# A change to a kernel

A Trainium2 kernel in raw Bass. Each change is traced through the code before it is run; then its result is given, and at the end why.

## The kernel

This version passes the check below. Parts that the changes do not touch are left out, as marked.

~~~python
from contextlib import ExitStack
import concourse.bass as bass
from concourse import mybir
ALU = mybir.AluOpType
ACT = mybir.ActivationFunctionType
AX = mybir.AxisListType
F32 = mybir.dt.float32
BF16 = mybir.dt.bfloat16
F16 = mybir.dt.float16
F8 = mybir.dt.float8e4
I32 = mybir.dt.int32
U32 = mybir.dt.uint32
U8 = mybir.dt.uint8
RMAX = bass.bass_isa.ReduceOp.max
ds = bass.ds
P = 128
F8_ONE = 56
EPS = 1e-5
SHIFT = 64.0
# ... lines 20 to 25 stand in the diff
        self.eng, self.sem, self.base, self.n = eng, sem, base, 0
    def then(self, ins):
        ins.then_inc(self.sem, 1)
        self.n += 1
    def wait(self):
        self.eng.wait_ge(self.sem, self.base + self.n)
def over(ap, shape, axis):
    return ap.unsqueeze(axis).to_broadcast(shape)
def build(nc, x, adj_t, g0_w, g0_b, g0_a, gate_w, gate_b, w1, w2, w3, g1_wt, g1_b,
          router_wt, router_b, f_w1, f_b1, f_w2, f_b2, out):
    N, D = x.shape
    NB = N // P
    E0, _, H0 = w1.shape
    E1 = router_wt.shape[1]
    H1 = f_w1.shape[1] // E1
    HC0 = H0 // P
    TOP = 2
    TILES = N * TOP // P + E0
    ROWS = TILES * P
    EH1 = E1 * H1
    KC1 = EH1 // P
# ... lines 47 to 54 stand in the diff
        def ps(name, shape, dt, ctx=whole):
            return ctx.enter_context(nc.psum_tensor(name, shape, dt))
        def sem(name):
            return whole.enter_context(nc.semaphore(name))
        equal_one = sb("equal_one", [P, NB, N], U8)
# ... lines 60 to 73 stand in the diff
            v.then(dve.reciprocal(t, root))
            v.wait()
            v.then(dve.tensor_tensor(t, t, var, ALU.mult))
            v.wait()
            v.then(dve.tensor_tensor(t, t, root, ALU.add))
            v.wait()
            v.then(dve.reciprocal(r, t))
            v.wait()
            v.then(dve.tensor_scalar(r, r, 2.0, None, ALU.mult))
        def row_norms(dve, v, var_ready, root_ready, arrived=None):
            Q = NB // 4
            for q in range(4):
                if arrived:
                    dve.wait_ge(arrived[q], 16)
                with dve.Fori(0, Q) as c:
                    dve.bn_stats(stats[:, ds(c + q * Q, 1), :], xs[:, ds(c + q * Q, 1), :]).then_inc(v.sem, 1)
            v.n += NB
            v.wait()
# ... lines 92 to 94 left out
            v.wait()
            v.then(dve.tensor_scalar(mean[:, :], mean[:, :], 0.5, None, ALU.mult))
            v.then(dve.tensor_tensor(tmp[2][:, :], tmp[2][:, :], tmp[2][:, :], ALU.mult))
            v.wait()
            v.then(dve.scalar_tensor_tensor(out=tmp[3][:, :], in0=tmp[2][:, :], scalar=D / 4.0, in1=tmp[3][:, :],
                                            op0=ALU.mult, op1=ALU.add))
            v.wait()
            dve.tensor_scalar(tmp[0][:, :], tmp[3][:, :], 1.0 / D, EPS, ALU.mult, ALU.add).then_inc(var_ready, 1)
            dve.wait_ge(root_ready, 1)
            inverse_root(dve, v, rstd[:, :], tmp[0][:, :], tmp[1][:, :], tmp[2][:, :])
            v.wait()
        attend_ctx = ExitStack()
        parts = sb("parts", [P, NB, V3], BF16, attend_ctx)
        with ExitStack() as ctx:
            G = 4
# ... lines 110 to 116 stand in the diff
            ha = sb("ha", [P, G, D], F32, ctx)
            values = sb("values", [P, NB, PART], F32, ctx)
            score = sb("score", [P, NB], F32, ctx)
            hsum = sb("hsum", [P, NB], F32, ctx)
            top = sb("top", [P, 2], F32, ctx)
            ps_t = ps("ps_t", [P, 2, G * P], F32, ctx)
            ps_v = ps("ps_v", [P, 2, G * D], F32, ctx)
            x_in = [sem(f"x_in{i}") for i in range(4)]
            w_in, zeroed, cleared = sem("w_in"), sem("zeroed"), sem("cleared")
            ids_ready, ids_zero = sem("ids_ready"), sem("ids_zero")
            v_a, var_ready, root_ready = sem("v_a"), sem("var_ready"), sem("root_ready")
            xn_ready, xt_ready, xt_copied = sem("xn_ready"), sem("xt_ready"), sem("xt_copied")
            val_ready, val_copied, hb_ready, h_ready = sem("val_ready"), sem("val_copied"), sem("hb_ready"), sem("h_ready")
            h_free = sem("h_free")
            local_top, all_top, weight_ready, high_ready, mid_ready = sem("local_top"), sem("all_top"), sem("weight_ready"), sem("high_ready"), sem("mid_ready")
            bias_ready = sem("bias_ready")
            with nc.Block() as block:
                @block.sync
                def _(sp):
                    q = NB // 4
                    for i in range(4):
                        sp.dma_start(xs[:, i * q:(i + 1) * q, :],
                                     x[i * q * P:(i + 1) * q * P, :].rearrange("(c p) d -> p c d", p=P)).then_inc(x_in[i], 16)
# ... lines 140 to 153 stand in the diff
                @block.scalar
                def _(act):
                    act.dma_start(w_sb[:, :], g0_w).then_inc(w_in, 16)
                    act.dma_start(b_bc[:, :], g0_b.partition_broadcast(P)).then_inc(w_in, 16)
# ... lines 158 to 164 stand in the diff
                        for k in range(2):
                            g = i * 2 + k
                            act.wait_ge(xt_ready, g + 1)
                            act.activation(xnt[:, k, :], ps_t[:, k, :], ACT.Copy).then_inc(xt_copied, 1)
                            act.wait_ge(val_ready, g + 1)
                            act.activation(values[:, ds(g * G, G), 0:D],
                                           ps_v[:, k, :].rearrange("p (c d) -> p c d", c=G), ACT.Copy).then_inc(val_copied, 1)
                            act.wait_ge(hb_ready, g + 1)
                            act.activation(h[:, k, :, :], h[:, k, :, :], ACT.Tanh).then_inc(h_ready, 1)
                    act.wait_ge(bias_ready, 1)
                    act.activation(values[:, :, D], score[:, :], ACT.Exp, bias=top[:, 0:1]).then_inc(weight_ready, 1)
                    act.wait_ge(high_ready, 1)
                    act.activation(parts[:, :, 0:PART], values[:, :, :], ACT.Copy).then_inc(high_ready, 1)
                    act.wait_ge(mid_ready, 1)
                    act.activation(parts[:, :, PART:2 * PART], values[:, :, :], ACT.Copy).then_inc(mid_ready, 1)
                    act.wait_ge(cleared, 16)
# ... lines 181 to 187 stand in the diff
                            pe.wait_ge(xn_ready, g + 1)
                            for c in range(G):
                                t = pe.transpose(ps_t[:, k, c * P:(c + 1) * P], xn[:, k, c, :], ident[:, :])
                            t.then_inc(xt_ready, 1)
                            pe.wait_ge(xt_copied, g + 1)
                            for c in range(G):
                                m = pe.matmul(ps_v[:, k, c * D:(c + 1) * D], xnt[:, k, c * P:(c + 1) * P], w_sb[:, :],
                                              start=True, stop=True)
                            m.then_inc(val_ready, 1)
                @block.vector
                def _(dve):
                    v = Steps(dve, v_a)
                    dve.memset(zeros[:, :], 0.0).then_inc(zeroed, 1)
                    row_norms(dve, v, var_ready, root_ready, x_in)
                    base = v.n
                    dve.wait_ge(w_in, 48)
                    STEPS = 1
                    with dve.Fori(0, NB // G // 2) as i:
                        for k in range(2):
# ... lines 207 to 213 left out
                            dve.tensor_tensor(h[:, k, :, :], values[:, ds(g * G, G), 0:D],
                                              over(b_bc[:, :], [P, G, D], 1), ALU.add).then_inc(hb_ready, 1)
                            dve.wait_ge(h_ready, g + 1)
# ... lines 217 to 219 left out
                            dve.wait_ge(v_a, g * STEPS + (base + 1))
                            dve.tensor_reduce(score[:, ds(g * G, G)], ha[:, :, :], AX.X, ALU.add).then_inc(h_free, 1)
# ... lines 222 to 225 left out
                    dve.tensor_scalar(top[:, 0:1], top[:, 1:2], -1.0, SHIFT, ALU.mult, ALU.add).then_inc(bias_ready, 1)
                    dve.wait_ge(weight_ready, 1)
                    v.then(dve.tensor_scalar(hsum[:, :], hsum[:, :], 0.0, None, ALU.not_equal))
                    v.wait()
                    v.then(dve.tensor_tensor(values[:, :, D], values[:, :, D], hsum[:, :], ALU.mult))
                    v.wait()
                    dve.wait_ge(val_copied, NB // G)
                    dve.tensor_tensor(values[:, :, 0:D], values[:, :, 0:D],
                                      values[:, :, D:PART].to_broadcast([P, NB, D]), ALU.mult).then_inc(high_ready, 1)
# ... lines 235 to 238 left out
        with ExitStack() as ctx:
# ... lines 240 to 248 left out
            UN = 6
            NH = 2 * NB
            with nc.Block() as block:
# ... lines 252 to 256 left out
                def _(sp):
                    for j in range(NST):
                        load(sp, j, j % NST, None)
                    with sp.Fori(0, NH // NST - 1) as i:
                        for s in range(NST):
                            load(sp, i * NST + (s + NST), s, i * NST + (s + 1))
                    for j in range(NH // NST * NST, NH):
                        load(sp, j, j % NST, j - NST + 1)
                @block.tensor
                def _(pe):
                    with pe.Fori(0, NB // 2) as i:
                        for k in range(2):
                            b = i * 2 + k
                            pe.wait_ge(mask_ready, b * 2 + 2)
                            pe.wait_ge(agg_free, b + 1)
                            pe.ldweights(ident16[:, :], tile_position=(0, 0))
                            for c in range(NB):
                                m = pe.matmul(ps_a[:, k, 0:V3], mask[k][:, c * P:(c + 1) * P].bitcast(F8), parts[:, c, :],
                                              start=(c == 0), stop=(c == NB - 1))
                            m.then_inc(agg_ready, 1)
                @block.vector
                def _(dve):
# ... lines 279 to 285 left out
                    def finish(b, k, n):
# ... lines 287 to 294 left out
                        row = xs[:, ds(b, 1), :].rearrange("p a d -> p (a d)")
# ... lines 296 to 314 left out
                def _(pool):
                    pool.wait_ge(agg_ready, NB)
                @block.scalar
                def _(act):
                    act.wait_ge(agg_ready, NB)
        attend_ctx.close()
# ... lines 321 to 326 stand in the diff
            gb = sb("gb", [P, E0], F32, ctx)
            falling = sb("falling", [P, E0], F32, ctx)
            tile_edge = sb("tile_edge", [P, NB], F32, ctx)
            tile_no = sb("tile_no", [1, TILES], F32, ctx)
            logit = sb("logit", [P, NB, E0], F32, ctx)
# ... lines 332 to 337 left out
            best = [sb(f"best{k}", [P, NB], F32, ctx) for k in range(TOP)]
# ... lines 339 to 345 left out
            texp = sb("texp", [1, TILES], F32, ctx)
            ps_t = ps("ps_t2", [P, 2, G * P], F32, ctx)
            ps_l = ps("ps_l", [P, NB * E0], F32, ctx)
            ps_rank = ps("ps_rank", [P, E0 * NB], F32, ctx)
            ps_count = ps("ps_count", [P, E0 * NB], F32, ctx)
# ... lines 351 to 357 stand in the diff
                    sp.dma_start(gw[:, :], gate_w).then_inc(gate_in, 16)
                    sp.dma_start(gb[:, :], gate_b.partition_broadcast(P)).then_inc(gate_in, 16)
                @block.gpsimd
                def _(pool):
                    exact = dict(allow_small_or_imprecise_dtypes=True)
                    pool.iota(falling[:, :], pattern=[[-1, E0]], base=E0, channel_multiplier=0, **exact).then_inc(iotas, 1)
                    pool.iota(tile_edge[:, :], pattern=[[P, NB]], base=0, channel_multiplier=0, **exact).then_inc(iotas, 1)
                    pool.iota(tile_no[:, :], pattern=[[1, TILES]], base=0, channel_multiplier=0, **exact).then_inc(iotas, 1)
                    pool.memset(keep[:, :, :], 1.0).then_inc(iotas, 1)
# ... lines 367 to 378 stand in the diff
                    act.activation(tmp[1][:, :], tmp[0][:, :], ACT.Sqrt).then_inc(root_ready, 1)
                    with act.Fori(0, NB // G // 2) as i:
                        for k in range(2):
                            act.wait_ge(xt_ready, i * 2 + (k + 1))
                            act.activation(xnt[:, k, :], ps_t[:, k, :], ACT.Copy).then_inc(xt_copied, 1)
                    act.wait_ge(gap_ready, 1)
                    act.activation(gates[:, 1, :], tmp[0][:, :], ACT.Exp).then_inc(ratio_ready, 1)
                @block.tensor
                def _(pe):
                    pe.wait_ge(gate_in, 32)
                    for g in range(NB // G):
                        k = g % 2
                        pe.wait_ge(xn_ready, g + 1)
                        for c in range(G):
                            t = pe.transpose(ps_t[:, k, c * P:(c + 1) * P], xn[:, g * G + c, :], ident[:, :])
                        t.then_inc(xt_ready, 1)
                        pe.wait_ge(xt_copied, g + 1)
                        for c in range(G):
                            b = g * G + c
# ... lines 398 to 403 stand in the diff
                    pe.matmul(ps_count[:, :], ones16[:, :], rhs, start=True, stop=True).then_inc(count_ready, 1)
                @block.vector
                def _(dve):
                    v = Steps(dve, v_c)
                    row_norms(dve, v, var_ready, root_ready)
                    with dve.Fori(0, NB // G) as g:
                        for c in range(G):
                            b = g * G + c
                            n = dve.tensor_scalar(xn[:, ds(b, 1), :].rearrange("p a d -> p (a d)"),
                                                  xs[:, ds(b, 1), :].rearrange("p a d -> p (a d)"),
# ... lines 414 to 420 stand in the diff
                                             over(gb[:, :], S3, 1), ALU.add))
                    v.wait()
                    for k in range(TOP):
                        v.then(dve.tensor_reduce(best[k][:, :], logit[:, :, :], AX.X, ALU.max))
                        v.wait()
                        v.then(dve.tensor_tensor(pick[:, :, :], logit[:, :, :], over(best[k][:, :], S3, 2), ALU.is_ge))
                        v.wait()
                        v.then(dve.tensor_tensor(pick[:, :, :], pick[:, :, :], over(falling[:, :], S3, 1), ALU.mult))
                        v.wait()
                        v.then(dve.tensor_reduce(which[:, :], pick[:, :, :], AX.X, ALU.max))
                        v.wait()
                        v.then(dve.tensor_tensor(hot[k][:, :, :], over(falling[:, :], S3, 1), over(which[:, :], S3, 2), ALU.is_equal))
                        v.wait()
                        if k == 0:
                            v.then(dve.scalar_tensor_tensor(out=logit[:, :, :], in0=hot[0][:, :, :], scalar=TOPK_LOW,
                                                            in1=logit[:, :, :], op0=ALU.mult, op1=ALU.add))
                            v.wait()
                    dve.tensor_tensor(both[:, :, :].rearrange("p e b -> p b e"), hot[0][:, :, :], hot[1][:, :, :], ALU.add)\
                       .then_inc(both_ready, 1)
                    dve.tensor_tensor(tmp[0][:, :], best[1][:, :], best[0][:, :], ALU.subtract).then_inc(gap_ready, 1)
                    dve.wait_ge(ratio_ready, 1)
                    v.then(dve.tensor_scalar(tmp[1][:, :], gates[:, 1, :], 1.0, None, ALU.add))
                    v.wait()
                    v.then(dve.reciprocal(gates[:, 0, :], tmp[1][:, :]))
                    v.wait()
                    v.then(dve.tensor_tensor(gates[:, 1, :], gates[:, 1, :], gates[:, 0, :], ALU.mult))
                    dve.wait_ge(count_ready, 1)
                    v.then(dve.tensor_tensor_scan(upto[:, :, :].rearrange("p e b -> p (e b)"), keep[:, :, :].rearrange("p e b -> p (e b)"),
                                                  ps_count[:, :], 0.0, ALU.mult, ALU.add))
                    v.wait()
                    v.then(dve.tensor_tensor(over_edge[:, :, :], upto[:, :, NB - 1:NB].to_broadcast([P, E0, NB]),
                                             over(tile_edge[:, :], [P, E0, NB], 1), ALU.is_gt))
                    v.wait()
# ... lines 454 to 456 left out
                    v.wait()
                    v.then(dve.tensor_tensor_scan(cum[:, :], ones_e[:, :], ntiles[:, :], 0.0, ALU.mult, ALU.add))
                    v.wait()
                    v.then(dve.tensor_tensor(first_row[:, :], cum[:, :], ntiles[:, :], ALU.subtract))
                    v.wait()
# ... lines 462 to 464 left out
                    v.wait()
                    v.then(dve.tensor_tensor(place[:, :, :], place[:, :, :], over(first_row[:, :], [P, E0, NB], 2), ALU.add))
                    v.wait()
                    for k in range(TOP):
                        v.then(dve.tensor_tensor(pick[:, :, :], hot[k][:, :, :], place[:, :, :].rearrange("p e b -> p b e"), ALU.mult))
# ... lines 470 to 476 stand in the diff
                    v.then(dve.tensor_reduce(texp[:, :], past[:, :, :], AX.X, ALU.add))
# ... lines 478 to 507 stand in the diff
                for s in range(UN):
                    step(s, s, s)
                with eng.Fori(1, TILES // UN) as i:
                    for j in range(UN):
# ... lines 512 to 617 stand in the diff
            with nc.Block() as block:
# ... lines 619 to 631 stand in the diff
                    act.activation(tmp[1][:, :], tmp[0][:, :], ACT.Sqrt).then_inc(root_ready, 1)
                    Q = NB // 4
                    for q in range(4):
                        c = slice(q * Q, (q + 1) * Q)
                        act.wait_ge(xn_ready, (q + 1) * Q)
                        act.activation(parts2[:, c, 0:D], xn[:, c, :], ACT.Copy).then_inc(high_ready, 1)
                @block.vector
# ... lines 639 to 649 stand in the diff
                    v.wait()
                    base = v.n
# ... lines 652 to 661 left out
                    for q in range(4):
                        c = slice(q * Q, (q + 1) * Q)
                        dve.wait_ge(high_ready, q + 1)
                        v.then(dve.tensor_tensor(parts2[:, c, D:2 * D], xn[:, c, :], parts2[:, c, 0:D], ALU.subtract))
        with ExitStack() as ctx:
# ... lines 667 to 686 left out
            xn = sb("xn3", [P, 2, 2, D], F16, ctx)
# ... lines 688 to 711 left out
            stored = [sem(f"stored_m{i}") for i in range(2)]
# ... lines 713 to 723 left out
            def runs(known, lag):
                return known is None or 0 <= known - lag < NB
            def has(known, lag, before):
                return known is None or known - lag >= before
            with nc.Block() as block:
                @block.sync
                def _(sp):
                    for n in wide:
                        sp.dma_start(raw[n][:, :], source[n]).then_inc(w_in, 16)
                    sp.dma_start(rb[:, :], router_b.partition_broadcast(P)).then_inc(w_in, 16)
                    sp.dma_start(fb1[:, :], f_b1).then_inc(w_in, 16)
                    def step(u, k, known):
                        if runs(known, 3):
                            sp.wait_ge(fin_ready, u - 2)
                            sp.dma_start(out.rearrange("(b p) d -> b p d", p=P)[ds(u - 3, 1), :, :].rearrange("b p d -> p (b d)"),
                                         fin[:, 1 - k, :]).then_inc(stored[1 - k], 16)
                    in_steps(sp, step)
                    sp.wait_ge(stored[0], NB // 2 * 16)
                    sp.wait_ge(stored[1], NB // 2 * 16)
                @block.gpsimd
                def _(pool):
# ... lines 745 to 751 left out
                    pool.affine_select(out=flat, in_=flat, compare_op=ALU.is_ge, fill=0.0, base=0,
                                       pattern=[[1, EH1]], channel_multiplier=-H1).then_inc(const_ready, 1)
                    pool.wait_ge(const_ready, 3)
                    pool.affine_select(out=flat, in_=flat, compare_op=ALU.is_gt, fill=0.0, base=H1,
                                       pattern=[[-1, EH1]], channel_multiplier=H1).then_inc(const_ready, 1)
# ... lines 757 to 765 left out
                def _(act):
# ... lines 767 to 807 left out
                def _(pe):
                    THREE = ((0, 0), (0, 1), (1, 0))
# ... lines 810 to 885 left out
                def _(dve):
# ... lines 887 to 892 left out
                    def step(u, k, known):
# ... lines 894 to 924 left out
                        if runs(known, 1):
                            row = xs[:, ds(u - 1, 1), :].rearrange("p a d -> p (a d)")
# ... lines 927 to 962 left out
                    def stored_upto(u, k, known):
                        if known is not None:
                            return (known - 3) // 2 * 16
                        return (u - k) * 8 + (k - 3) // 2 * 16
# ... lines 967 to 992 left out
        args.append(nc.dram_tensor(name, v.shape, mybir.dt.from_np(v.dtype), kind="ExternalInput").ap())
# ... lines 994 to 997 left out
~~~

## The check

Each version is built for the chip and then run in the instruction-level simulator with its race detector on. The run must end, and the outputs must be finite and agree with the reference within bounds. A version can fail by a data race, a semaphore race, a deadlock, NaN or inf, wrong values, a read of memory that it has not written, or a refusal by the build. The simulator fills memory that was never written with NaN and refuses most reads of bytes that still belong to an earlier tile. The race detector takes semaphore waits and drains, with what follows from them, as order. Queue order serves between TensorE's matmuls and transposes, except in the row-tile case below; on another engine it does not order a compute instruction's write after an earlier compute instruction's read, whatever the distance. It also counts as data races, when nothing orders them, two engines on one PSUM bank and 32-partition quadrant, reads included; two matmuls from different row tiles of one tiling mode into one bank and quadrant; and two Pool instructions in which different Q7 cores both read or both write the same 16 partitions, the cores being counted from each operand's start partition. A wait on an engine's compute instruction covers its earlier compute instructions. Most reads of SBUF or PSUM bytes last written under another tensor's name are refused, padding included.

## Change 1, to the kernel above

~~~diff
--- before.py
+++ after.py
@@ -20,6 +20,7 @@
 S_X = 4096.0
 S_W = 256.0
 S_H = 64.0
+S_E = 16.0
 NEVER = 2.0 ** 100
 class Steps:
     def __init__(self, eng, sem, base=0):
@@ -47,8 +48,9 @@
     V3 = 3 * (D + 1)
     V2 = 2 * D + 1
     PART = D + 1
-    sorted_x = nc.dram_tensor("sorted_x", (ROWS, D), F32).ap()
-    sorted_y = nc.dram_tensor("sorted_y", (ROWS, D), F32).ap()
+    ROW = 2 * D + 4
+    sorted_x = nc.dram_tensor("sorted_x", (ROWS, ROW), F16).ap()
+    expert_rows = nc.dram_tensor("expert_rows", (1 + TOP * N, D), F32).ap()
     with ExitStack() as whole:
         def sb(name, shape, dt, ctx=whole):
             return ctx.enter_context(nc.sbuf_tensor(name, shape, dt))
@@ -60,14 +62,13 @@
         xs = sb("xs", [P, NB, D], F32)
         ident = sb("ident", [P, P], F32)
         ident16 = sb("ident16", [P, P], F16)
-        before = sb("before", [P, P], BF16)
-        ones16 = sb("ones16", [P, P], BF16)
         stats = sb("stats", [P, NB, 6], F32)
         mean = sb("mean", [P, NB], F32)
         rstd = sb("rstd", [P, NB], F32)
         tmp = [sb(f"tmp{i}", [P, NB], F32) for i in range(4)]
         pos = sb("pos", [P, TOP, NB], U32)
         gates = sb("gates", [P, TOP, NB], F32)
+        row_ids = sb("row_ids", [P, TOP, NB], U32)
         tile_w12 = sb("tile_w12", [1, TILES], I32)
         tile_w3 = sb("tile_w3", [1, TILES], I32)
         def inverse_root(dve, v, r, var, root, t):
@@ -110,7 +111,7 @@
             w_sb = sb("w_sb", [P, D], F32, ctx)
             b_bc = sb("b_bc", [P, D], F32, ctx)
             a_bc = sb("a_bc", [P, D], F32, ctx)
-            zeros = sb("zeros", [P, D], F32, ctx)
+            zeros = sb("zeros", [P, ROW], F16, ctx)
             xn = sb("xn", [P, 2, G, D], F32, ctx)
             xnt = sb("xnt", [P, 2, G * P], F32, ctx)
             h = sb("h", [P, 2, G, D], F32, ctx)
@@ -140,14 +141,10 @@
                 @block.gpsimd
                 def _(pool):
                     pool.memset(ident[:, :], 0.0).then_inc(ids_zero, 1)
-                    pool.memset(before[:, :], 1.0).then_inc(ids_zero, 1)
-                    pool.memset(ones16[:, :], 1.0).then_inc(ids_zero, 1)
-                    pool.wait_ge(ids_zero, 3)
+                    pool.wait_ge(ids_zero, 1)
                     pool.affine_select(out=ident[:, :], in_=ident[:, :], compare_op=ALU.not_equal, fill=1.0,
                                        base=0, pattern=[[-1, P]], channel_multiplier=1).then_inc(ids_ready, 1)
-                    pool.affine_select(out=before[:, :], in_=before[:, :], compare_op=ALU.is_gt, fill=0.0,
-                                       base=0, pattern=[[1, P]], channel_multiplier=-1).then_inc(ids_ready, 1)
-                    pool.wait_ge(ids_ready, 2)
+                    pool.wait_ge(ids_ready, 1)
                     pool.tensor_copy(ident16[:, :], ident[:, :]).then_inc(ids_ready, 1)
                     pool.wait_ge(local_top, 1)
                     pool.partition_all_reduce(top[:, 1:2], top[:, 0:1], P, RMAX).then_inc(all_top, 1)
@@ -158,7 +155,7 @@
                     act.dma_start(a_bc[:, :], g0_a.rearrange("d a -> (a d)").partition_broadcast(P)).then_inc(w_in, 16)
                     act.wait_ge(zeroed, 1)
                     act.dma_start(sorted_x.rearrange("(t p) d -> p t d", p=P),
-                                  over(zeros[:, :], [P, TILES, D], 1)).then_inc(cleared, 16)
+                                  over(zeros[:, :], [P, TILES, ROW], 1)).then_inc(cleared, 16)
                     act.wait_ge(var_ready, 1)
                     act.activation(tmp[1][:, :], tmp[0][:, :], ACT.Sqrt).then_inc(root_ready, 1)
                     with act.Fori(0, NB // G // 2) as i:
@@ -181,7 +178,7 @@
                 @block.tensor
                 def _(pe):
                     pe.wait_ge(w_in, 48)
-                    pe.wait_ge(ids_ready, 3)
+                    pe.wait_ge(ids_ready, 2)
                     with pe.Fori(0, NB // G // 2) as i:
                         for k in range(2):
                             g = i * 2 + k
@@ -321,6 +318,8 @@
         with ExitStack() as ctx:
             G = 4
             TOPK_LOW = -3e38
+            before = sb("before", [P, P], BF16, ctx)
+            ones16 = sb("ones16", [P, P], BF16, ctx)
             xn = sb("xn_rows", [P, NB, D], F32, ctx)
             xnt = sb("xnt_r", [P, 2, G * P], F32, ctx)
             gw = sb("gw", [P, E0], F32, ctx)
@@ -351,7 +350,7 @@
             v_c, var_ready, root_ready = sem("v_c"), sem("var_ready2"), sem("root_ready2")
             gate_in, xn_ready, xt_ready, xt_copied = sem("gate_in"), sem("xn_ready2"), sem("xt_ready2"), sem("xt_copied2")
             iotas, logit_ready, gap_ready, ratio_ready = sem("iotas"), sem("logit_ready"), sem("gap_ready"), sem("ratio_ready")
-            both_ready, count_ready, pos_ready, scattered = sem("both_ready"), sem("count_ready"), sem("pos_ready"), sem("scattered")
+            both_ready, count_ready = sem("both_ready"), sem("count_ready")
             with nc.Block() as block:
                 @block.sync
                 def _(sp):
@@ -367,12 +366,14 @@
                     pool.memset(ones_e[:, :], 1.0).then_inc(iotas, 1)
                     pool.wait_ge(iotas, 5)
                     pool.memset(keep[:, :, 0:1], 0.0).then_inc(iotas, 1)
-                    pool.wait_ge(pos_ready, 2)
-                    for c in range(NB):
-                        for k in range(TOP):
-                            pool.indirect_dma_start(out=sorted_x, out_offset=bass.IndirectOffsetOnAxis(ap=pos[:, k, c:c + 1], axis=0),
-                                                    in_=xn[:, c, :], in_offset=None).then_inc(scattered, 16)
-                    pool.wait_ge(scattered, 16 * TOP * NB)
+                    pool.memset(before[:, :], 1.0).then_inc(iotas, 1)
+                    pool.memset(ones16[:, :], 1.0).then_inc(iotas, 1)
+                    pool.wait_ge(iotas, 8)
+                    pool.affine_select(out=before[:, :], in_=before[:, :], compare_op=ALU.is_gt, fill=0.0,
+                                       base=0, pattern=[[1, P]], channel_multiplier=-1).then_inc(iotas, 1)
+                    pool.iota(row_ids[:, :, :].rearrange("p k b -> p (k b)"), pattern=[[P, TOP * NB]], base=1,
+                              channel_multiplier=1).then_inc(iotas, 1)
+                    pool.wait_ge(iotas, 10)
                 @block.scalar
                 def _(act):
                     act.wait_ge(var_ready, 1)
@@ -398,6 +399,7 @@
                             m = pe.matmul(ps_l[:, b * E0:(b + 1) * E0], xnt[:, k, c * P:(c + 1) * P], gw[:, :],
                                           start=True, stop=True)
                         m.then_inc(logit_ready, 1)
+                    pe.wait_ge(iotas, 10)
                     pe.wait_ge(both_ready, 1)
                     rhs = both[:, :, :].rearrange("p e b -> p (e b)")
                     pe.matmul(ps_rank[:, :], before[:, :], rhs, start=True, stop=True)
@@ -414,7 +416,7 @@
                                                   mean[:, ds(b, 1)], rstd[:, ds(b, 1)], ALU.subtract, ALU.mult)
                         n.then_inc(xn_ready, 1)
                     S3 = [P, NB, E0]
-                    dve.wait_ge(iotas, 6)
+                    dve.wait_ge(iotas, 10)
                     dve.wait_ge(gate_in, 32)
                     dve.wait_ge(logit_ready, NB // G)
                     v.then(dve.tensor_tensor(logit[:, :, :], ps_l[:, :].rearrange("p (b e) -> p b e", e=E0),
@@ -470,7 +472,7 @@
                         v.wait()
                         v.then(dve.tensor_reduce(best[k][:, :], pick[:, :, :], AX.X, ALU.add))
                         v.wait()
-                        dve.tensor_copy(pos[:, k, :], best[k][:, :]).then_inc(pos_ready, 1)
+                        v.then(dve.tensor_copy(pos[:, k, :], best[k][:, :]))
                     S = [1, TILES, E0]
                     v.then(dve.tensor_tensor(past[:, :, :], over(tile_no[:, :], S, 2), over(cum[0:1, :], S, 1), ALU.is_ge))
                     v.wait()
@@ -478,30 +480,95 @@
                     v.wait()
                     v.then(dve.tensor_scalar(texp[:, :], texp[:, :], float(E0 - 1), None, ALU.min))
                     v.wait()
-                    v.then(dve.tensor_scalar(tile_w12[:, :], texp[:, :], float(2 * H0), None, ALU.mult))
-                    v.then(dve.tensor_scalar(tile_w3[:, :], texp[:, :], float(HC0 * D), None, ALU.mult))
-                    v.wait()
+                    v.then(dve.tensor_scalar(tile_w12[:, :], texp[:, :], float(4 * H0), None, ALU.mult))
+                    v.then(dve.tensor_scalar(tile_w3[:, :], texp[:, :], float(2 * HC0 * D), None, ALU.mult))
+                    v.then(dve.tensor_scalar(rstd[:, :], rstd[:, :], S_X, None, ALU.mult))
+                    v.wait()
+        expert_ctx = ExitStack()
+        w12 = sb("w12", [P, E0, 2, 2 * H0], F16, expert_ctx)
+        w3s = sb("w3s", [P, E0, 2, HC0 * D], F16, expert_ctx)
         with ExitStack() as ctx:
-            UN = 4
-            w12 = sb("w12", [P, E0, 2 * H0], F32, ctx)
-            w3s = sb("w3s", [P, E0, HC0, D], F32, ctx)
-            xt = sb("xt", [P, UN, D], F32, ctx)
-            xT = sb("xT", [P, 2, P], F32, ctx)
-            gate_act = sb("gate_act", [P, 2, H0], F32, ctx)
-            hid = sb("hid", [P, 2, H0], F32, ctx)
-            hT = sb("hT", [P, 2, H0], F32, ctx)
+            R = 4
+            normed = sb("normed", [P, D], F32, ctx)
+            row = sb("row", [P, R, TOP, ROW], F16, ctx)
+            raw12 = sb("raw12", [P, 2, 2 * H0], F32, ctx)
+            raw3 = sb("raw3", [P, 2, HC0 * D], F32, ctx)
+            raw_in = [sem(f"raw_in{i}") for i in range(2)]
+            high_made, low_made = sem("high_made"), sem("low_made")
+            n_ready, pair_ready, rows_ready = sem("n_ready"), sem("pair_ready"), sem("rows_ready")
+            scattered = [sem(f"scattered{i}") for i in range(R)]
+            with nc.Block() as block:
+                @block.sync
+                def _(sp):
+                    for e in range(E0):
+                        if e >= 2:
+                            sp.wait_ge(low_made, 2 * (e - 1))
+                        sp.dma_start(raw12[:, e % 2, 0:H0], w1[e, :, :]).then_inc(raw_in[e % 2], 16)
+                        sp.dma_start(raw12[:, e % 2, H0:2 * H0], w2[e, :, :]).then_inc(raw_in[e % 2], 16)
+                        sp.dma_start(raw3[:, e % 2, :].rearrange("p (c o) -> p c o", c=HC0),
+                                     w3[e, :, :].rearrange("(c p) o -> p c o", p=P)).then_inc(raw_in[e % 2], 16)
+                @block.gpsimd
+                def _(pool):
+                    for c in range(NB):
+                        pool.wait_ge(rows_ready, c + 1)
+                        pool.wait_ge(pair_ready, c * 3 + 3)
+                        for k in range(TOP):
+                            pool.indirect_dma_start(out=sorted_x, out_offset=bass.IndirectOffsetOnAxis(ap=pos[:, k, c:c + 1], axis=0),
+                                                    in_=row[:, c % R, k, :], in_offset=None).then_inc(scattered[c % R], 16)
+                    for r in range(R):
+                        pool.wait_ge(scattered[r], 16 * TOP * NB // R)
+                @block.scalar
+                def _(act):
+                    for c in range(NB):
+                        act.wait_ge(pair_ready, c * 3 + 1)
+                        act.activation(row[:, c % R, 1, 0:2 * D], row[:, c % R, 0, 0:2 * D], ACT.Copy).then_inc(rows_ready, 1)
+                        if c % 2 == 0:
+                            e = c // 2
+                            act.wait_ge(raw_in[e % 2], 48 * (e // 2 + 1))
+                            act.activation(w12[:, e, 0, :], raw12[:, e % 2, :], ACT.Copy, scale=S_W).then_inc(high_made, 1)
+                            act.activation(w3s[:, e, 0, :], raw3[:, e % 2, :], ACT.Copy, scale=S_W).then_inc(high_made, 1)
+                @block.vector
+                def _(dve):
+                    for c in range(NB):
+                        if c >= 1:
+                            dve.wait_ge(pair_ready, c * 3 - 2)
+                        dve.tensor_scalar(normed[:, :], xs[:, c, :], mean[:, c:c + 1], rstd[:, c:c + 1],
+                                          ALU.subtract, ALU.mult).then_inc(n_ready, 1)
+                        if c >= R:
+                            dve.wait_ge(scattered[c % R], 16 * TOP * (c // R))
+                        dve.tensor_scalar(row[:, c % R, 0, 0:D], xs[:, c, :], mean[:, c:c + 1], rstd[:, c:c + 1],
+                                          ALU.subtract, ALU.mult).then_inc(n_ready, 1)
+                        dve.wait_ge(n_ready, c * 2 + 2)
+                        dve.tensor_tensor(row[:, c % R, 0, D:2 * D], normed[:, :], row[:, c % R, 0, 0:D], ALU.subtract)\
+                           .then_inc(pair_ready, 1)
+                        dve.tensor_copy(row[:, c % R, :, 2 * D:2 * D + 2].bitcast(U32), row_ids[:, :, c:c + 1]).then_inc(pair_ready, 1)
+                        dve.tensor_copy(row[:, c % R, :, 2 * D + 2:ROW].bitcast(F32), gates[:, :, c:c + 1]).then_inc(pair_ready, 1)
+                        if c % 2 == 0:
+                            e = c // 2
+                            dve.wait_ge(high_made, 2 * e + 1)
+                            dve.scalar_tensor_tensor(out=w12[:, e, 1, :], in0=raw12[:, e % 2, :], scalar=S_W, in1=w12[:, e, 0, :],
+                                                     op0=ALU.mult, op1=ALU.subtract).then_inc(low_made, 1)
+                            dve.wait_ge(high_made, 2 * e + 2)
+                            dve.scalar_tensor_tensor(out=w3s[:, e, 1, :], in0=raw3[:, e % 2, :], scalar=S_W, in1=w3s[:, e, 0, :],
+                                                     op0=ALU.mult, op1=ALU.subtract).then_inc(low_made, 1)
+        with ExitStack() as ctx:
+            UN = 8
+            HP = 4
+            xt = sb("xt", [P, UN, ROW], F16, ctx)
+            xT = sb("xT", [P, 2, 2, P], F16, ctx)
+            hid = sb("hid", [P, 2, HC0 * P], F32, ctx)
+            hT = sb("hT", [P, HP, 2, HC0 * P], F16, ctx)
             y = sb("y", [P, 2, D], F32, ctx)
-            ps_x = ps("ps_x", [P, 2, 512], F32, ctx)
+            ps_x = ps("ps_x", [P, 2, 2 * 512], F16, ctx)
             ps_h = ps("ps_h", [P, 2, 512], F32, ctx)
-            ps_ht = ps("ps_ht", [P, 2, 512], F32, ctx)
             ps_y = ps("ps_y", [P, 2, 512], F32, ctx)
-            w_in = [sem(f"w_in_e{i}") for i in range(3)]
             row_in = [sem(f"row_in{i}") for i in range(UN)]
             stored = [sem(f"stored{i}") for i in range(2)]
             tx_ready, x_copied, h_ready, gated, hid_ready = sem("tx_ready"), sem("x_copied"), sem("h_ready_e"), sem("gated"), sem("hid_ready")
-            ht_ready, ht_copied, y_ready, y_copied = sem("ht_ready"), sem("ht_copied"), sem("y_ready"), sem("y_copied")
-            w12f = w12[:, :, :].rearrange("p e n -> p (e n)")
-            w3f = w3s[:, :, :, :].rearrange("p e c n -> p (e c n)")
+            high_ready, hp_ready, y_ready, y_scaled = sem("high_ready_e"), sem("hp_ready_e"), sem("y_ready"), sem("y_scaled")
+            w12f = w12[:, :, :, :].rearrange("p e t n -> p (e t n)")
+            w3f = w3s[:, :, :, :].rearrange("p e t n -> p (e t n)")
+            THREE = ((0, 0), (0, 1), (1, 0))
             LAST = TILES + 3
             assert TILES % UN == 0
             def in_steps(eng, step):
@@ -512,106 +579,118 @@
                         step(i * UN + j, j, None)
                 for s in range(TILES, LAST):
                     step(s, s % UN, s)
-            def runs(s, known, lag):
+            def runs(known, lag):
                 return known is None or 0 <= known - lag < TILES
+            def has(known, lag, before):
+                return known is None or known - lag >= before
             with nc.Block() as block:
                 @block.sync
                 def _(sp):
-                    sp.dma_start(w12[:, :, 0:H0], w1.rearrange("e d h -> d e h")).then_inc(w_in[0], 16)
-                    sp.dma_start(w12[:, :, H0:2 * H0], w2.rearrange("e d h -> d e h")).then_inc(w_in[1], 16)
-                    for c in range(HC0):
-                        sp.dma_start(w3s[:, :, c, :], w3[:, c * P:(c + 1) * P, :].rearrange("e p o -> p e o")).then_inc(w_in[2], 16)
                     def load(s, j, known):
-                        if not runs(s, known, 0):
+                        if not runs(known, 0):
                             return
                         if known is None:
-                            sp.wait_ge(tx_ready, s - (UN - 1))
+                            sp.wait_ge(stored[j % 2], (s - j) * 8 - 16 * (UN // 2) + 16 * (j // 2 + 1))
                         sp.dma_start(xt[:, j, :], sorted_x.rearrange("(t p) d -> t p d", p=P)[ds(s, 1), :, :]
                                      .rearrange("t p d -> p (t d)")).then_inc(row_in[j], 16)
                     in_steps(sp, load)
                 @block.gpsimd
                 def _(pool):
-                    pool.wait_ge(y_copied, TILES)
+                    for t in range(TILES):
+                        pool.wait_ge(y_scaled, t + 1)
+                        pool.indirect_dma_start(out=expert_rows, out_offset=bass.IndirectOffsetOnAxis(ap=xt[:, t % UN, 2 * D:2 * D + 2].bitcast(U32), axis=0),
+                                                in_=y[:, t % 2, :], in_offset=None).then_inc(stored[t % 2], 16)
+                    pool.wait_ge(stored[0], TILES // 2 * 16)
+                    pool.wait_ge(stored[1], TILES // 2 * 16)
                 @block.scalar
                 def _(act):
                     def step(s, j, known):
-                        if runs(s, known, 0):
+                        if runs(known, 0):
                             k = j % 2
                             act.wait_ge(tx_ready, s + 1)
-                            act.activation(xT[:, k, :], ps_x[:, k, 0:P], ACT.Copy).then_inc(x_copied, 1)
-                        if runs(s, known, 1):
+                            if has(known, 0, 2):
+                                act.wait_ge(h_ready, s - 1)
+                            act.activation(xT[:, k, :, :], ps_x[:, k, 0:2 * P], ACT.Copy).then_inc(x_copied, 1)
+                        if runs(known, 1):
                             k = (j - 1) % 2
                             act.wait_ge(h_ready, s)
-                            act.activation(gate_act[:, k, :], ps_h[:, k, 0:H0], ACT.Silu).then_inc(gated, 1)
-                        if runs(s, known, 3):
-                            k = (j - 3) % 2
-                            act.wait_ge(y_ready, s - 2)
-                            if known is None or known - 3 >= 2:
-                                act.wait_ge(stored[k], stored_upto(s, j, known))
-                            act.activation(y[:, k, :], ps_y[:, k, 0:D], ACT.Copy).then_inc(y_copied, 1)
-                            act.wait_ge(y_copied, s - 2)
-                            act.dma_start(sorted_y.rearrange("(t p) d -> t p d", p=P)[ds(s - 3, 1), :, :]
-                                          .rearrange("t p d -> p (t d)"), y[:, k, :]).then_inc(stored[k], 16)
-                    def stored_upto(s, j, known):
-                        if known is not None:
-                            return (known - 3) // 2 * 16
-                        return (s - j) * 8 + (j - 3) // 2 * 16
+                            if has(known, 1, 2):
+                                act.wait_ge(hp_ready, s - 2)
+                            act.activation(hid[:, k, :], ps_h[:, k, 0:H0], ACT.Silu, scale=1.0 / (S_X * S_W)).then_inc(gated, 1)
+                        if runs(known, 2):
+                            k = (j - 2) % 2
+                            act.wait_ge(hid_ready, s - 1)
+                            if has(known, 2, HP):
+                                act.wait_ge(y_ready, s - (HP + 1))
+                            act.activation(hT[:, (j - 2) % HP, 0, :], hid[:, k, :], ACT.Copy).then_inc(high_ready, 1)
                     in_steps(act, step)
-                    act.wait_ge(stored[0], TILES // 2 * 16)
-                    act.wait_ge(stored[1], TILES // 2 * 16)
                 @block.tensor
                 def _(pe):
                     def row_round(s, j, known):
                         return (known // UN + 1) * 16 if known is not None else (s - j) * (16 // UN) + 16
                     def step(s, j, known):
-                        if runs(s, known, 0):
+                        if runs(known, 0):
                             pe.wait_ge(row_in[j], row_round(s, j, known))
-                            pe.transpose(ps_x[:, j % 2, 0:P], xt[:, j, :], ident[:, :]).then_inc(tx_ready, 1)
-                        if runs(s, known, 1):
+                            if has(known, 0, 2):
+                                pe.wait_ge(x_copied, s - 1)
+                            for a in range(2):
+                                t = pe.transpose(ps_x[:, j % 2, a * P:(a + 1) * P], xt[:, j, a * D:(a + 1) * D], ident16[:, :])
+                            t.then_inc(tx_ready, 1)
+                        if runs(known, 1):
                             k = (j - 1) % 2
-                            if known == 1:
-                                for w in w_in:
-                                    pe.wait_ge(w, 16 if w is not w_in[2] else 16 * HC0)
-                            off = pe.value_load(tile_w12[0:1, ds(s - 1, 1)], min_val=0, max_val=(E0 - 1) * 2 * H0)
+                            off = pe.value_load(tile_w12[0:1, ds(s - 1, 1)], min_val=0, max_val=(E0 - 1) * 4 * H0)
                             pe.wait_ge(x_copied, s)
-                            pe.matmul(ps_h[:, k, :], xT[:, k, :], w12f[:, ds(off, 2 * H0)], start=True, stop=True).then_inc(h_ready, 1)
-                        if runs(s, known, 2):
-                            k = (j - 2) % 2
-                            pe.wait_ge(hid_ready, s - 1)
+                            if has(known, 1, 2):
+                                pe.wait_ge(hid_ready, s - 2)
+                            for c in range(2 * HC0):
+                                for a, b in THREE:
+                                    m = pe.matmul(ps_h[:, k, c * P:(c + 1) * P], w12f[:, ds(off + (a * 2 * H0 + c * P), P)], xT[:, k, b, :],
+                                                  start=(a + b == 0), stop=(a == 1))
+                            m.then_inc(h_ready, 1)
+                        if runs(known, 3):
+                            k = (j - 3) % 2
+                            off = pe.value_load(tile_w3[0:1, ds(s - 3, 1)], min_val=0, max_val=(E0 - 1) * 2 * HC0 * D)
+                            pe.wait_ge(hp_ready, s - 2)
+                            if has(known, 3, 2):
+                                pe.wait_ge(y_scaled, s - 4)
                             for c in range(HC0):
-                                t = pe.transpose(ps_ht[:, k, c * P:(c + 1) * P], hid[:, k, c * P:(c + 1) * P], ident[:, :])
-                            t.then_inc(ht_ready, 1)
-                        if runs(s, known, 3):
-                            k = (j - 3) % 2
-                            off = pe.value_load(tile_w3[0:1, ds(s - 3, 1)], min_val=0, max_val=(E0 - 1) * HC0 * D)
-                            pe.wait_ge(ht_copied, s - 2)
-                            if known is None or known - 3 >= 2:
-                                pe.wait_ge(y_copied, s - 4)
-                            for c in range(HC0):
-                                m = pe.matmul(ps_y[:, k, 0:D], hT[:, k, c * P:(c + 1) * P], w3f[:, ds(off + c * D, D)],
-                                              start=(c == 0), stop=(c == HC0 - 1))
+                                for a, b in THREE:
+                                    m = pe.matmul(ps_y[:, k, 0:D], hT[:, (j - 3) % HP, a, c * P:(c + 1) * P],
+                                                  w3f[:, ds(off + (b * HC0 * D + c * D), D)],
+                                                  start=(c + a + b == 0), stop=(c + a == HC0))
                             m.then_inc(y_ready, 1)
                     in_steps(pe, step)
                 @block.vector
                 def _(dve):
                     def step(s, j, known):
-                        if runs(s, known, 1):
+                        if runs(known, 1):
                             k = (j - 1) % 2
                             dve.wait_ge(gated, s)
-                            dve.tensor_tensor(hid[:, k, :], gate_act[:, k, :], ps_h[:, k, H0:2 * H0], ALU.mult).then_inc(hid_ready, 1)
-                        if runs(s, known, 2):
-                            k = (j - 2) % 2
-                            dve.wait_ge(ht_ready, s - 1)
-                            if known is None or known - 2 >= 2:
-                                dve.wait_ge(y_ready, s - 3)
-                            dve.tensor_copy(hT[:, k, :], ps_ht[:, k, 0:H0]).then_inc(ht_copied, 1)
+                            dve.scalar_tensor_tensor(out=hid[:, k, :], in0=ps_h[:, k, H0:2 * H0], scalar=S_E / (S_X * S_W),
+                                                     in1=hid[:, k, :], op0=ALU.mult, op1=ALU.mult).then_inc(hid_ready, 1)
+                        if runs(known, 2):
+                            dve.wait_ge(high_ready, s - 1)
+                            dve.tensor_tensor(hT[:, (j - 2) % HP, 1, :], hid[:, (j - 2) % 2, :], hT[:, (j - 2) % HP, 0, :], ALU.subtract)\
+                               .then_inc(hp_ready, 1)
+                        if runs(known, 3):
+                            k = (j - 3) % 2
+                            dve.wait_ge(y_ready, s - 2)
+                            if has(known, 3, 2):
+                                dve.wait_ge(stored[k], stored_upto(s, j, known))
+                            dve.tensor_scalar(y[:, k, :], ps_y[:, k, 0:D], xt[:, (j - 3) % UN, 2 * D + 2:ROW].bitcast(F32),
+                                              1.0 / (S_W * S_E), ALU.mult, ALU.mult).then_inc(y_scaled, 1)
+                    def stored_upto(s, j, known):
+                        if known is not None:
+                            return (known - 3) // 2 * 16
+                        return (s - j) * 8 + (j - 3) // 2 * 16
                     in_steps(dve, step)
+        expert_ctx.close()
         mean_ctx = ExitStack()
         parts2 = sb("parts2", [P, NB, V2], F16, mean_ctx)
         with ExitStack() as ctx:
             rows = sb("rows", [P, TOP, NB, D], F32, ctx)
             v_d, var_ready, root_ready = sem("v_d"), sem("var_ready3"), sem("root_ready3")
-            gathered = [sem(f"gathered{i}") for i in range(NB)]
+            gathered = [sem(f"gathered{i}") for i in range(8)]
             xn_ready, high_ready, bias_in = sem("xn_ready3"), sem("high_ready3"), sem("bias_in")
             wb = sb("wb", [P, D], F32, ctx)
             xn = rows[:, 0, :, :]
@@ -619,13 +698,12 @@
                 @block.sync
                 def _(sp):
                     sp.dma_start(wb[:, :], g1_b.partition_broadcast(P)).then_inc(bias_in, 16)
-                @block.gpsimd
-                def _(pool):
-                    for c in range(NB):
+                    for q in range(len(gathered)):
+                        c = NB // len(gathered)
                         for k in range(TOP):
-                            pool.indirect_dma_start(out=rows[:, k, c, :], out_offset=None, in_=sorted_y,
-                                                    in_offset=bass.IndirectOffsetOnAxis(ap=pos[:, k, c:c + 1], axis=0))\
-                                .then_inc(gathered[c], 16)
+                            lo = 1 + k * N + q * c * P
+                            sp.dma_start(rows[:, k, q * c:(q + 1) * c, :],
+                                         expert_rows[lo:lo + c * P, :].rearrange("(c p) d -> p c d", p=P)).then_inc(gathered[q], 16)
                 @block.scalar
                 def _(act):
                     act.wait_ge(var_ready, 1)
@@ -639,11 +717,11 @@
                 def _(dve):
                     v = Steps(dve, v_d)
                     v.then(dve.memset(parts2[:, :, 2 * D:V2], 1.0))
-                    for c in range(NB):
-                        dve.wait_ge(gathered[c], 16 * TOP)
+                    for q in range(len(gathered)):
+                        c = slice(q * NB // len(gathered), (q + 1) * NB // len(gathered))
+                        dve.wait_ge(gathered[q], 16 * TOP)
                         for k in range(TOP):
-                            v.then(dve.scalar_tensor_tensor(out=xs[:, c, :], in0=rows[:, k, c, :], scalar=gates[:, k, c:c + 1],
-                                                            in1=xs[:, c, :], op0=ALU.mult, op1=ALU.add))
+                            v.then(dve.tensor_tensor(xs[:, c, :], xs[:, c, :], rows[:, k, c, :], ALU.add))
                             v.wait()
                     row_norms(dve, v, var_ready, root_ready)
                     v.then(dve.tensor_scalar(rstd[:, :], rstd[:, :], S_X, None, ALU.mult))
~~~

### Trace

1. Hunks in order.
- `S_E` is new.
- `sorted_x` becomes F16 of width `ROW = 2*D+4`, and `expert_rows` replaces `sorted_y`.
- `before` and `ones16` move to the router context; `row_ids` is new.
- `zeros` becomes F16 of width ROW, and the clearing DMA follows it.
- The `ids_zero` and `ids_ready` counts shrink.
- The router Pool stream gets more `iotas` and loses the scatter; `pos_ready` and `scattered` go.
- `tile_w12` and `tile_w3` have doubled strides, and `rstd` is scaled by S_X.
- A new block splits weights into `w12`/`w3s`, builds `row` and scatters it, using `raw_in`, `high_made`, `low_made`, `n_ready`, `pair_ready`, `rows_ready`, `scattered[4]`.
- The expert loop is rewritten with UN=8, F16 operands and an indirect store.
- The last part loads `rows` with eight plain pairs of DMAs and adds them.

2. Shapes. `ps_h` holds 2*H0 in 512 columns, so H0=256 and HC0=2. `e = c // 2` covers all experts if E0=NB/2. With NB=16 and E0=8, TILES=40, a multiple of 8. These sizes are inferred; the input program is not printed in full.

3. First block. Pool increments `ids_zero` once, then waits 1. `affine_select` brings `ids_ready` to 1 and `tensor_copy` to 2, and PE waits 2. `zeros` is fully memset before `zeroed`, and the scalar queue waits on it. The counts agree.

4. Router `iotas`: three iotas, `keep` and `ones_e` give 5; the `keep` column gives 6; `before` and `ones16` give 8; `affine_select` 9; `row_ids` 10. PE waits 10 before `before` is used, and DVE waits 10. `row_ids` holds 1+p+128*(k*NB+b), which is 1+k*N+token.

5. Does `rstd*S_X` overwrite values still being read by the normalisation? DVE queue order would not order that. But DVE waited `logit_ready >= NB//G`, behind PE's waits on every `xn_ready`. Ordered.

6. New block, weights. For e=0, raw slot 0 gets three DMAs, 48, and ACT waits 48. For e=2, SP waits `low_made` 2, both low parts of e=0; those follow ACT's `high_made`. ACT then waits 96. For e=7 the wait is `low_made` 12, expert 5's second. No increment of the next round can arrive early.

7. New block, rows. At c=0 `n_ready` is 2, then `pair_ready` 1, 2, 3. ACT waits 1 and copies columns 0:256 to choice 1, while DVE writes columns 256:260, which are disjoint. At c=1 `normed` is overwritten after `pair_ready` 1, its reader. At c=4 DVE waits `scattered[0] >= 32`, both DMAs of c=0. ACT's write of slot 0 follows through `pair_ready` 13. At c=15 the wait is 96. Pool waits `rows_ready` c+1 and 3c+3. No gap.

8. Bitcasts: a row is 520 bytes and the id begins at byte 512, gate at 516, both 4-byte aligned. Could the gate's raw halves be a NaN in F16? The low half of a float32 may look like one. Only DMAs carry these halves under the F16 name; compute reads them through `.bitcast`. ACT's copy stops at 2*D and PE's transposes stop at 2*D. A byte copy preserves them. Whether a DMA checks its values is not settled by the code, so a small risk stays.

9. Expert loads. At s=8, j=0: 64-64+16=16 on `stored[0]`, tile 0. At s=9, `stored[1]` 16, tile 1. At s=16: 80, the fifth even tile, tile 8. At s=39, j=7: 256-64+64=256 on `stored[1]`, the sixteenth odd tile, tile 31. The store follows the transposes, the gate read and the offset use.

10. `ps_x`: a slot is 1024 F16, one bank. At s=2 PE waits `x_copied` 1. The transpose keeps F16 and 128 is even. ACT writes `xT` slot 0 at s=2 after `h_ready` 1, tile 0's matmuls. The output is [P,2,P] against an input of [P,256]: equal count, both contiguous, though the builder's view of unequal ranks is not shown.

11. `ps_h`: tile t=s-1 waits `hid_ready` s-2, tile t-2, which itself follows ACT's SiLU. Each c group starts with `a+b==0` and ends with (1,0) before the next start, so clearing the bank's bits harms no open group. Output is hidden unit by row, and `w12f` offset e*4*H0 + a*2*H0 + c*P matches the tensor. ACT and DVE touch one bank in turn through `gated`.

12. `hid` is rewritten after `hp_ready` s-2, tile s-3. `hT` at s=6 writes tile 4's slot 0 after `y_ready` 1, tile 0. `w3f` strides match 2*HC0*D, start is the first product and stop falls on c=1, a=1. `ps_y` waits `y_scaled` s-4, tile s-5. `y` waits: s=5 gives 16; s=8, j=0 gives 64-32=32 for tile 5; s=42 gives 304 for tile 39. All right.

13. Deadlock? PE step s needs `hp_ready` of tile s-3, made at DVE step s-1, and load s needs tile s-8, scaled at DVE step s-5. Both depend on earlier steps. The tail runs s=40 to 42.

14. Values: normalised entries stay under about 11.3, times 4096 is 46k, inside F16. Scales S_X*S_W and S_W*S_E cancel. The product of two low parts is dropped, a negligible loss.

15. `expert_rows`: every padding row has id 0 and gate 0. Duplicates in one scatter land on row 0, and the DMA page of the Trainium skill says one writer's data is kept. All write zero and the reader starts at row 1. Are stores of tiles t and t+1 ordered? No: only stores two or more tiles apart are, through `stored[k]`. Both can write row 0, notably in unused trailing tiles. The old scatter also had unordered indirect writes into one tensor, but at distinct rows, so it does not close this. Whether the detector follows indices row by row decides it; the risk stays open.

16. Last block: each `gathered[q]` gets 32, rows 1+k*N+q*c*P match ids, and `v.wait()` orders the two additions. Contexts close in stack order; w12 and w3s need 24 KiB together.

17. Weighing: the counts, slots, strides and scales all agree. The riskiest new access is the shared dummy row 0, harmless to values but unordered between neighbouring stores; next comes F16-named DMA of gate bits. For reuse of `xt`, the wait on `stored[j % 2]` closes the hazard. The forecast is a pass, with a data race as the main alternative.

Verdict before the run: it passes the check (chance of passing: 66 in 100).

### Result

The version produced NaN or inf.

~~~text
NonfiniteError: row has 6 nan elements, 0.018028846153846156%
~~~

## Trying a fix

Step 8 named this risk. The 6 elements are 0.01803% of 33280 = 128 * 260, one scatter source `row[:, c % R, k, :]`: low halves of gates read as F16. Both DMAs need a finite view; F32 provides it, since pairs of finite halves are never NaN.

~~~diff
--- before.py
+++ after.py
@@ -50,5 +50,5 @@
     PART = D + 1
     ROW = 2 * D + 4
-    sorted_x = nc.dram_tensor("sorted_x", (ROWS, ROW), F16).ap()
+    sorted_x = nc.dram_tensor("sorted_x", (ROWS, ROW // 2), F32).ap()
     expert_rows = nc.dram_tensor("expert_rows", (1 + TOP * N, D), F32).ap()
     with ExitStack() as whole:
@@ -112,5 +112,5 @@
             b_bc = sb("b_bc", [P, D], F32, ctx)
             a_bc = sb("a_bc", [P, D], F32, ctx)
-            zeros = sb("zeros", [P, ROW], F16, ctx)
+            zeros = sb("zeros", [P, ROW // 2], F32, ctx)
             xn = sb("xn", [P, 2, G, D], F32, ctx)
             xnt = sb("xnt", [P, 2, G * P], F32, ctx)
@@ -156,5 +156,5 @@
                     act.wait_ge(zeroed, 1)
                     act.dma_start(sorted_x.rearrange("(t p) d -> p t d", p=P),
-                                  over(zeros[:, :], [P, TILES, ROW], 1)).then_inc(cleared, 16)
+                                  over(zeros[:, :], [P, TILES, ROW // 2], 1)).then_inc(cleared, 16)
                     act.wait_ge(var_ready, 1)
                     act.activation(tmp[1][:, :], tmp[0][:, :], ACT.Sqrt).then_inc(root_ready, 1)
@@ -515,5 +515,5 @@
                         for k in range(TOP):
                             pool.indirect_dma_start(out=sorted_x, out_offset=bass.IndirectOffsetOnAxis(ap=pos[:, k, c:c + 1], axis=0),
-                                                    in_=row[:, c % R, k, :], in_offset=None).then_inc(scattered[c % R], 16)
+                                                    in_=row[:, c % R, k, :].bitcast(F32), in_offset=None).then_inc(scattered[c % R], 16)
                     for r in range(R):
                         pool.wait_ge(scattered[r], 16 * TOP * NB // R)
@@ -592,5 +592,5 @@
                         if known is None:
                             sp.wait_ge(stored[j % 2], (s - j) * 8 - 16 * (UN // 2) + 16 * (j // 2 + 1))
-                        sp.dma_start(xt[:, j, :], sorted_x.rearrange("(t p) d -> t p d", p=P)[ds(s, 1), :, :]
+                        sp.dma_start(xt[:, j, :].bitcast(F32), sorted_x.rearrange("(t p) d -> t p d", p=P)[ds(s, 1), :, :]
                                      .rearrange("t p d -> p (t d)")).then_inc(row_in[j], 16)
                     in_steps(sp, load)
~~~

A finite F16 high half cannot give a float32 word an all-ones exponent, and ids and gates are finite words, so clearing, scatter and load all move finite F32 data. Each row stays 520 bytes, with the same slots and counts. The view itself brings little risk, as the same bitcast form is already used on these tensors. The main risk was hidden by this stop: neighbouring stores both write row 0 of `expert_rows` unordered, which may show as a data race. Chance of passing: 77 in 100.

The patched version failed with a data race.

~~~text
RaceCondition: Single-core race (core 0)
WRITE(expert_rows) without proper synchronization with prior op WRITE(expert_rows) that updates stored0 to 576, but this WRITE only waited on stored0 >= 560. Both are SDMA packets (numbered per (queue, engine) ring, over the whole run, in the order their producers registered them): prior is packets on SWDGE queue 0 (qPoolDynamic) engines 8,9,10,11,12,13,14,15 (#134 on engine 0); current is packets on SWDGE queue 0 (qPoolDynamic) engines 8,9,10,11,12,13,14,15 (#135 on engine 0): the two DMAs spray these bytes over their engines differently (or the simulator does not know which engine moves whic [cut]
[cut]
~~~

### A second try, on top of the first

The first fault is gone: the run reached the expert stores, and the race it hid shows. 576 is 36 * 16, the completion of tile 70's store on `stored[0]`. The current write waited only 560, tile 68's count, which fits tile 71: Pool issues it after `y_scaled` 72, and DVE's `stored_upto` wait orders only stores two or more tiles apart. Padding rows carry id 0 from the cleared `sorted_x`, so both stores can write row 0 of `expert_rows`, as step 15 feared. The new `stored[t % 2]` store set this off. This repair orders each store after the whole preceding one. Pool, which issues all stores, can wait for that completion; every older store then follows through the chain. The message is cut after the engine lists, inside the reason that it gives.

~~~diff
--- before.py
+++ after.py
@@ -599,4 +599,6 @@
                     for t in range(TILES):
                         pool.wait_ge(y_scaled, t + 1)
+                        if t >= 1:
+                            pool.wait_ge(stored[(t - 1) % 2], ((t - 1) // 2 + 1) * 16)
                         pool.indirect_dma_start(out=expert_rows, out_offset=bass.IndirectOffsetOnAxis(ap=xt[:, t % UN, 2 * D:2 * D + 2].bitcast(U32), axis=0),
                                                 in_=y[:, t % 2, :], in_offset=None).then_inc(stored[t % 2], 16)
~~~

Tile 71 now waits `stored[0]` at 576, so tile 70's write has landed on every engine, and the same holds for each neighbouring pair. Each wait names a store already issued, so no cycle arises, and the next increment of that semaphore is issued after the wait. Repeated zero ids inside one store remain, but all write zeros and row 0 is never read. The last block and the final values have not yet been reached by a run and carry the remaining risk. Chance of passing: 85 in 100.

The patched version passed the check.

The first run bears out the F32 view: the scatter and the load no longer stop it. The second passed the check and bears out the row-0 race; the patched version was not run on a chip. The patch cures both faults for the check and keeps the packed rows. It gives up having two expert stores in flight, even where neighbouring tiles have no padding. Repeated zero ids inside one store remain, and the check accepts them.

## Why change 1 failed

The rule that decides the first failure: a DMA's source operand is tested for finiteness at the dtype of its access pattern. It is inferred from the runs, since `row` is still declared F16 in the patched version and only its view in the scatter changed. Before the change the scatter moved F32 rows of `xn`, and the gates were not packed into them. The bytes were right all along, so the retyping satisfies the check rather than curing damage. The Trainium skill's page on DMA makes the default operation a memcpy; by that, a chip is not harmed (not run).

The rule of the second: two DMAs that write the same bytes need the first one's full completion before the second is issued. Nothing orders writes across engines, or a write after an earlier write in one ring. Before the change each tile's plain store went to its own rows of `sorted_y`, so neighbours needed no order. Here both write zeros into a row that is not read.

On a chip. Only the checker objects to this; by the code and the pages no harm to the result on a chip follows (not run).

The trace in hindsight. Step 8 reached the place and rated it too low. It noted that "The low half of a float32 may look like one", then leaned on "A byte copy preserves them". That answers whether the values survive, not whether the check objects to a NaN in a DMA operand, although NaN or inf is among its failures. Counting would have made it near certain that such a pattern occurs: the low half is F16-nonfinite about once in 32, and the scatters carry TOP × N gates.

Step 15's suspicion was right as well, though the first failure hid it: the second run reported unordered stores into `expert_rows`, where by the ids only row 0 can be shared. Step 17 named a data race as the main alternative to a pass, and that was the second fault. Step 2's inferred 40 tiles were too few, since the race message reaches tile 70; the semaphore formulas in steps 6, 7, 9 and 12 do not rest on that number and hold. The tail of "s=40 to 42" in step 13 and the "24 KiB together" in step 16 rest on step 2's sizes and are wrong too: the tail starts later, and the weights need more. The patched version keeps the shared dummy row and orders the stores.

To carry over. When a change packs float32 or integer fields into a tile of a narrower float type, check each DMA operand at the dtype of its access pattern for bit patterns that read as NaN or inf, and estimate how many random mantissa halves will hit one. When padding rows share one dummy destination, order every pair of stores that can reach it, not only those that share a buffer slot.
